# A change to a kernel

A Trainium2 kernel in raw Bass. Each change is traced through the code before it is run; then its result is given, and at the end why.

## The inputs

From the reference program:

~~~python
kernel_name = 'mk_decoder_postln_d1_seqx_r4_3b62a7'
~~~

The reference program's inputs, by name, type and shape:

~~~text
x: float32 [16, 256, 512]
ctx_2048: float32 [16, 256, 512]
L0_attn_Wq: float32 [3, 512, 512]
L0_attn_Wk: float32 [3, 512, 512]
L0_attn_Wv: float32 [3, 512, 512]
L0_attn_fc_w: float32 [512, 512]
L0_attn_fc_b: float32 [512]
L0_xattn_gamma: float32 []
L0_ffn_W_up: float32 [2048, 512]
L0_ffn_W_gate: float32 [2048, 512]
L0_ffn_W_down: float32 [512, 2048]
~~~

## The kernel

This version passes the check below. Parts that the changes do not touch are left out, as marked.

~~~python
from contextlib import ExitStack
import concourse.bass as bass
from concourse import mybir
F32 = mybir.dt.float32
F16 = mybir.dt.float16
ACT = mybir.ActivationFunctionType
ALU = mybir.AluOpType
AXX = mybir.AxisListType.X
RMAX = bass.bass_isa.ReduceOp.max
P = 128
EPS_LN = 1e-5
EPS_Q = 1e-8
class Signal:
    def __init__(self, sem, per, by=1):
        self.sem, self.per, self.by = sem, per, by
    def at(self, batch, count):
        return (batch * self.per + count) * self.by
def decoder_layer(nc, x, xT, ctx_n, ctx_t, wq, wk, wv, fcT, fcb, gamma, wu, wg, wd, out):
    B, N, E = x.shape
    H = wq.shape[0]
    F = wu.shape[1]
    KT = E // P
    MT = N // P
    DH = 32
    XH = N // DH
    HG = P // DH
    FT = F // P
    PAIRS = FT // 2
# ... lines 29 to 32 left out
    QS = 64.0
    KTOP = 4096.0
    MROW = 4096.0
# ... lines 36 to 39 left out
    XSC = 1.0 / (QS * KTOP * DH ** 0.5)
    DSC = 1.0 / (HS * X2S * X2S)
    BLOCKS = [("G", 0, 0), ("G", 0, 1), ("G", 1, 0), ("G", 1, 1), ("S", 0, 0), ("G", 2, 0), ("G", 2, 1),
              ("S", 1, 0), ("S", 2, 0)] + [("V", h, m) for h in range(H) for m in range(MT)]
    GV = [j for j, b in enumerate(BLOCKS) if b[0] != "S"]
    SB = [j for j, b in enumerate(BLOCKS) if b[0] == "S"]
# ... lines 46 to 54 stand in the diff
        def signal(name, per, by=1):
            return Signal(ctx.enter_context(nc.semaphore(name)), per, by)
        bank = {n: ctx.enter_context(nc.psum_tensor("bank_" + n, [P, 512], F32))
                for n in ("L0", "L1", "S0", "S1", "U", "G", "O", "T")}
        L = [bank["L0"], bank["L1"]]
        S = [bank["S0"], bank["S1"]]
# ... lines 61 to 66 left out
        stage = sb("stage", [P, 1024], F32)
        xTs = sb("xT_split", [P, 2, KT, N], F16)
        xn = sb("x_rows", [P, MT, E], F32)
# ... lines 70 to 73 left out
        ksplit = sb("key_split", [P, 2, MT, E], F16)
# ... lines 75 to 77 left out
        den = work_a[:, 5120:5632]
        x1 = work_b[:, 0:1024].rearrange("p (m e) -> p m e", m=MT)
        hl = work_b[:, 1024:2048].bitcast(F16).rearrange("p (s m e) -> p s m e", s=2, m=MT)
        Qst = work_b[:, 2048:4096].bitcast(F16).rearrange("p (h e) -> p h e", h=XH)
        Kst = work_b[:, 4096:6144].bitcast(F16).rearrange("p (h e) -> p h e", h=XH)
        Pe = work_c[:, 0:2048].rearrange("p (v e) -> p v e", v=HG)
        Psum = work_c[:, 2048:4096].rearrange("p (v e) -> p v e", v=HG)
        x2 = work_c[:, 4096:5120].rearrange("p (m e) -> p m e", m=MT)
        x2T = work_c[:, 5120:6144].bitcast(F16).rearrange("p (s k n) -> p s k n", s=2, k=KT)
        hs = work_c[:, 6144:7168].bitcast(F16).rearrange("p (b s e n) -> p b s e n", b=2, s=2, e=2)
        th = work_c[:, 7168:8192].rearrange("p (b e) -> p b e", b=2)
        ws = sb("weight_split", [P, 2, H, MT, N], F16)
        fcb_b = sb("fcb_b", [P, E], F32)
        gam = sb("gam", [P, 1], F32)
        ones = sb("ones", [P, P], F32)
# ... lines 93 to 100 stand in the diff
        sm = sb("exp_sum", [P, H, MT], F32)
        rs = sb("exp_sum_inv", [P, H, MT], F32)
        r4 = sb("weight_scale", [P, H, MT], F32)
# ... lines 104 to 107 left out
        sc = sb("scales", [P, 24], F32)
# ... lines 109 to 120 left out
        consts = signal("consts", 0)
# ... lines 122 to 142 left out
        xT_lo = signal("xT_lo", 1)
        xn_ld = signal("xn_ld", 1, 16)
        xb_rdy = signal("xb_rdy", 1)
# ... lines 146 to 154 left out
        w_lo = signal("w_lo", H)
        y1_rdy = signal("y1_rdy", MT)
# ... lines 157 to 183 stand in the diff
        y2_rdy = signal("y2_rdy", MT)
        x2_rdy = signal("x2_rdy", 1)
        x2_hi = signal("x2_hi", 1)
        x2_lo = signal("x2_lo", 1)
        xt_mm = signal("xt_mm", 2)
        xt_ev = signal("xt_ev", 2)
# ... lines 190 to 194 left out
        h_hi = signal("h_hi", PAIRS)
        h_lo = signal("h_lo", PAIRS)
        dn_mm = signal("dn_mm", PAIRS)
        y3_rdy = signal("y3_rdy", MT)
        out_rdy = signal("out_rdy", 1)
        out_st = signal("out_st", 1, 16)
# ... lines 201 to 203 left out
        ln_rs = [signal(f"ln_rs{r}", 1) for r in range(3)]
# ... lines 205 to 218 stand in the diff
        ring_of = lambda n: ring[SLOT[n]]
        @block.sync
        def _(sp):
            sp.dma_start(fcb_b[:, :], fcb.partition_broadcast(P)).then_inc(small_ld.sem, 16)
# ... lines 223 to 248 left out
            for n in range(7, 10):
# ... lines 250 to 257 stand in the diff
                    sp.dma_start(keys_t[:, :, :], ctx_t[b].rearrange("(k p) n -> p k n", p=P)).then_inc(
# ... lines 259 to 305 stand in the diff
        @block.gpsimd
        def _(pool):
# ... lines 308 to 313 stand in the diff
            pool.wait_ge(consts.sem, consts.at(0, 5))
            for t in (id16, id32):
                g.affine_select(out=t[:, :], in_=t[:, :], compare_op=ALU.not_equal, fill=1.0, base=0,
                                pattern=[[-1, P]], channel_multiplier=1).then_inc(consts.sem, 1)
            def all_max(rdy, done, dst, src, b, k=1):
                pool.wait_ge(rdy.sem, rdy.at(b, k))
                if not isinstance(b, int):
                    g.tensor_tensor(pause_c if rdy is am_c_rdy else pause_x, mhalf[:, 0:1], mhalf[:, 0:1],
                                    ALU.add)
                g.partition_all_reduce(dst, src, P, RMAX).then_inc(done.sem, 1)
            def rstd_of(r, b):
                pool.wait_ge(ln_ag[r].sem, ln_ag[r].at(b, MT))
                g.tensor_tensor(ve[r][:, :], mv[r][:, :, 1], eps[:, :], ALU.add).then_inc(ln_ve[r].sem, 1)
                pool.wait_ge(ln_ve[r].sem, ln_ve[r].at(b, 1))
                g.tensor_tensor(rstd[r][:, :], ve[r][:, :], mhalf[:, :], ALU.pow).then_inc(ln_rs[r].sem, 1)
            all_max(am_w_rdy, amr_w_rdy, amr_w, am_w, 0, 1)
# ... lines 330 to 342 stand in the diff
                        n = u * HG + v
                        pool.wait_ge(s2_exp.sem, s2_exp.at(b, n + 1))
                        if lt == 0:
                            if v == 0:
                                pool.wait_ge(den_mm.sem, den_mm.at(b, grp))
                            g.tensor_tensor(Psum[:, v, :], Pe[:, v, :], ones[:, 0:1].to_broadcast([P, E]),
                                            ALU.mult).then_inc(p_add.sem, 1)
                        else:
# ... lines 351 to 369 stand in the diff
            a = nc.scalar
            def tiles_ab(first):
# ... lines 372 to 377 left out
            def split_hi(dst, n):
                act.wait_ge(sw_rdy.sem, sw_rdy.at(0, n + 1))
                a.activation(dst[:, 0].rearrange("p h k e -> p (h k e)"), work_b[:, :], ACT.Copy,
                             scale=s_w).then_inc(ab_hi.sem, 1)
            def xT_split_hi(b):
                act.wait_ge(xs_step.sem, xs_step.at(b, 5))
                a.activation(xTs[:, 0].rearrange("p k n -> p (k n)"), stage[:, :], ACT.Copy,
                             scale=s_x).then_inc(xT_hi.sem, 1)
            tiles_ab(0)
            split_hi(A, 0)
# ... lines 388 to 394 stand in the diff
                    for m in range(MT):
# ... lines 396 to 408 stand in the diff
                            act.wait_ge(bias_rdy.sem, bias_rdy.at(i, h + 1))
                            if h == 2:
                                act.wait_ge(w_lo.sem, w_lo.at(i, 1))
                            for mt in range(MT):
                                last = a.activation(we[:, h % 2, mt, :], L[j % 2][:, mt * N:mt * N + N], ACT.Exp,
                                                    bias=nb[:, h, mt:mt + 1], scale=esc,
                                                    accum_out=sm[:, h, mt:mt + 1])
                            last.then_inc(e_done.sem, 1)
                        else:
                            dst = (Gs[:, h % 2, 0, 2 * m:2 * m + 2, :].rearrange("p k n -> p (k n)")
                                   if kind == "G" else Vs[:, 0, h, m, :])
# ... lines 420 to 433 stand in the diff
                def exps(u, v):
                    n = u * HG + v
# ... lines 436 to 442 stand in the diff
                            act.wait_ge(xsc_rdy.sem, xsc_rdy.at(b, 1))
                        exps(u, 0)
                        exps(u, 1)
                    if ffn:
# ... lines 447 to 452 stand in the diff
                    if ffn:
                        act.wait_ge(p_rdy.sem, p_rdy.at(f, u + 1))
                        a.activation(hs[:, u % 2, 0].rearrange("p e n -> p (e n)"), th[:, u % 2, :],
                                     ACT.Copy).then_inc(h_hi.sem, 1)
                    if u == 1 and att:
                        act.wait_ge(x1_rdy.sem, x1_rdy.at(i, 1))
                        if ffn:
                            act.wait_ge(xt_mm.sem, xt_mm.at(f, 2))
# ... lines 461 to 473 stand in the diff
            t_ = nc.tensor
            pe.wait_ge(consts.sem, consts.at(0, 7))
# ... lines 476 to 497 left out
            def split_products(dst, terms):
                for n, (lhs, rhs) in enumerate(terms):
# ... lines 500 to 516 stand in the diff
                        if pend:
                            s1(pend.pop(0))
                    if att:
# ... lines 520 to 539 left out
                            pe.wait_ge(gv_lo.sem, gv_lo.at(i, GV.index(BLOCKS.index(("G", h, 1))) + 1))
# ... lines 541 to 545 left out
                        else:
                            last = split_products(bk[:, :], [
                                (xTs[:, pl, k, m * P:(m + 1) * P], Bm[:, pr, h, k, :])
                                for pl, pr in PARTS for k in range(KT)])
# ... lines 550 to 560 stand in the diff
                            for mt in range(MT):
                                c0 = k * N + mt * P
# ... lines 563 to 573 stand in the diff
                    for n in range(MT):
                        j = NBLK + n
                        split_products(L[j % 2][:, :], [
                            (ws[:, pl, h, m, n * P:(n + 1) * P], Vs[:, pr, h, m, :])
                            for h in range(H) for m in range(MT) for pl, pr in PARTS]).then_inc(l_mm.sem, 1)
# ... lines 579 to 603 stand in the diff
                        if att:
                            pe.wait_ge(y1_rdy.sem, y1_rdy.at(i, MT))
                        pe.wait_ge(y3_rdy.sem, y3_rdy.at(f - 1, MT))
                    for n in range(MT):
                        for e in range(2):
                            for s in range(2):
                                last = t_.matmul(L[n][:, :], hs[:, u % 2, s, e, n * P:(n + 1) * P],
# ... lines 611 to 613 left out
                def pv(u):
# ... lines 615 to 619 left out
                    pe.wait_ge(s2_exp.sem, s2_exp.at(b, HG * (u + 1)))
                    for v in range(HG):
                        c0 = grp * P + v * DH
# ... lines 623 to 650 stand in the diff
            v_ = nc.vector
# ... lines 652 to 656 left out
            def x_absmax(b):
                dve.wait_ge(xT_ld.sem, xT_ld.at(b, 1))
                v_.tensor_reduce(am_x, stage[:, :], AXX, ALU.max, apply_absolute_value=True).then_inc(
                    am_x_rdy.sem, 1)
# ... lines 661 to 669 left out
            def x_lo(b):
                dve.wait_ge(xT_hi.sem, xT_hi.at(b, 1))
                v_.scalar_tensor_tensor(xTs[:, 1].rearrange("p k n -> p (k n)"), stage[:, :], s_x,
                                        xTs[:, 0].rearrange("p k n -> p (k n)"), ALU.mult,
                                        ALU.subtract).then_inc(xT_lo.sem, 1)
# ... lines 675 to 707 left out
            def ln_stats(r, b, src):
                for m in range(MT):
                    v_.bn_stats(bst[r][:, m, :], src[:, m, :]).then_inc(ln_st[r].sem, 1)
                dve.wait_ge(ln_st[r].sem, ln_st[r].at(b, MT))
                v_.memset(pause, 0.0)
                for m in range(MT):
                    v_.bn_aggr(mv[r][:, m, :], bst[r][:, m, :]).then_inc(ln_ag[r].sem, 1)
            def ln_apply(r, b, dst, src):
                dve.wait_ge(ln_rs[r].sem, ln_rs[r].at(b, 1))
                for m in range(MT):
                    last = v_.tensor_scalar(dst[:, m, :], src[:, m, :], mv[r][:, m, 0:1], rstd[r][:, m:m + 1],
                                            ALU.subtract, ALU.mult)
                return last
# ... lines 721 to 730 left out
            v_.memset(Kst[96:98, :, :], MROW).then_inc(krow.sem, 1)
            step(v_.tensor_scalar(half_u, mean_w[:, 0:1], 0.5 / X2S, None, ALU.mult))
# ... lines 733 to 739 stand in the diff
                    v_.reciprocal(rs[:, h, :], sm[:, h, :]).then_inc(sum_inv.sem, 1)
                    dve.wait_ge(sum_inv.sem, sum_inv.at(i, h + 1))
                    v_.tensor_scalar(r4[:, h, :], rs[:, h, :], WTOP, None, ALU.mult).then_inc(wsc_rdy.sem, 1)
                def weight_lo(h):
                    dve.wait_ge(w_hi.sem, w_hi.at(i, h + 1))
                    for m in range(MT):
# ... lines 746 to 751 stand in the diff
                    if att:
                        bk = L[j % 2]
                        if kind == "S":
# ... lines 755 to 760 left out
                        else:
# ... lines 762 to 764 left out
                            v_.scalar_tensor_tensor(lo, bk[:, :], DOWN, hi, ALU.mult,
                                                    ALU.subtract).then_inc(gv_lo.sem, 1)
                        if j - 1 in SB:
                            weight_scale(SB.index(j - 1))
# ... lines 769 to 793 stand in the diff
                        dve.wait_ge(l_mm.sem, l_mm.at(i, NBLK + n + 1))
                        v_.scalar_tensor_tensor(xn[:, n, :], L[(NBLK + n) % 2][:, :], asc, xn[:, n, :], ALU.mult,
                                                ALU.add).then_inc(y1_rdy.sem, 1)
                    dve.wait_ge(y1_rdy.sem, y1_rdy.at(i, MT))
                    ln_stats(0, i, xn)
                def pair_t(u):
                    dve.wait_ge(th_rdy.sem, th_rdy.at(f, u + 1))
                    v_.scalar_tensor_tensor(th[:, u % 2, :], th[:, u % 2, :], 1.0, bank["U"][:, :], ALU.add,
                                            ALU.mult).then_inc(t_rdy.sem, 1)
                def pair_p(u):
                    dve.wait_ge(g_mm.sem, g_mm.at(f, u + 1))
# ... lines 805 to 877 stand in the diff
    import numpy as np
# ... lines 879 to 897 left out
~~~

## The check

Each version is built for the chip and then run in the instruction-level simulator with its race detector on. The run must end, and the outputs must be finite and agree with the reference within bounds. A version can fail by a data race, a semaphore race, a deadlock, NaN or inf, wrong values, a read of memory that it has not written, or a refusal by the build. The simulator fills memory that was never written with NaN and refuses most reads of bytes that still belong to an earlier tile.

## Change 1, to the kernel above

~~~diff
--- before.py
+++ after.py
@@ -46,9 +46,8 @@
     NBLK = len(BLOCKS)
     NGV = len(GV)
     TILES = XH * KT
-    S1_FROM = 4
-    s1_of = {j: range(3 * (j - S1_FROM), min(3 * (j - S1_FROM) + 3, TILES)) for j in range(S1_FROM, NBLK)}
-    assert s1_of[NBLK - 1].stop == TILES
+    GT = TILES // MT
+    s1_of = {j: range(GT * j // NBLK, GT * (j + 1) // NBLK) for j in range(NBLK)}
     with ExitStack() as ctx:
         def sb(name, shape, dt):
             return ctx.enter_context(nc.sbuf_tensor(name, shape, dt))
@@ -93,8 +92,9 @@
         id16 = sb("id16", [P, P], F16)
         id32 = sb("id32", [P, P], F32)
         mhalf = sb("mhalf", [P, MT], F32)
+        mone = sb("mone", [P, 1], F32)
         eps = sb("eps", [P, MT], F32)
-        nm = sb("neg_max_rows", [TILES, 2, P], F16)
+        nm = sb("neg_max_rows", [GT, MT, 2, P], F16)
         xmx = sb("cross_max", [P, TILES], F32)
         cm = sb("col_max", [P, H, MT], F32)
         nb = sb("exp_bias", [P, H, MT], F32)
@@ -157,27 +157,28 @@
         x1_rdy = signal("x1_rdy", 1)
         q_hi = signal("q_hi", 1)
         q_lo = signal("q_lo", 1)
-        q_st = signal("q_st", 3 * HG, 16)
+        q_st = [signal(f"q_st{g}", 3 * HG, 16) for g in range(MT)]
         c_ld = signal("c_ld", 1, 16)
         am_c_rdy = signal("am_c_rdy", 1)
         amr_c_rdy = signal("amr_c_rdy", 1)
         cs_step = signal("cs_step", 3)
         k_hi = signal("k_hi", 1)
         k_lo = signal("k_lo", 1)
-        k_st = signal("k_st", 3 * HG, 16)
+        k_st = [signal(f"k_st{g}", 3 * HG, 16) for g in range(MT)]
         ct_ld = signal("ct_ld", 1, 16)
         xsc_rdy = signal("xsc_rdy", 1)
         s1_mm = signal("s1_mm", TILES)
         s1_max = signal("s1_max", TILES)
-        nt_mm = signal("nt_mm", 1)
-        nm_hi = signal("nm_hi", 1)
-        nm_lo = signal("nm_lo", 1)
-        nm_st = signal("nm_st", 2, 16)
+        nt_mm = signal("nt_mm", MT)
+        nm_hi = signal("nm_hi", MT)
+        nm_lo = signal("nm_lo", MT)
+        nm_st = signal("nm_st", 2 * MT, 16)
         s2_mm = signal("s2_mm", TILES)
         s2_exp = signal("s2_exp", TILES)
         p_add = signal("p_add", TILES)
         pv_mm = signal("pv_mm", 8)
         den_mm = signal("den_mm", MT)
+        den_ev = signal("den_ev", MT)
         den_inv = signal("den_inv", MT)
         o_read = signal("o_read", MT)
         x1_copy = signal("x1_copy", 1)
@@ -205,14 +206,13 @@
         block = ctx.enter_context(nc.Block())
         pause, pause_x, pause_c = (sc[:, n:n + 1] for n in (18, 19, 20))
         def run_stages(eng, stage_of):
-            stage_of(0, True, False, False, True)
-            stage_of(1, True, True, False, True)
-            stage_of(2, True, True, True, True)
+            flags = lambda i: (i < B, 1 <= i <= B, 2 <= i <= B + 1, i + 1 < B, i >= 3)
+            for i in range(3):
+                stage_of(i, *flags(i))
             with eng.Fori(3, B - 1) as i:
-                stage_of(i, True, True, True, True)
-            stage_of(B - 1, True, True, True, False)
-            stage_of(B, False, True, True, False)
-            stage_of(B + 1, False, False, True, False)
+                stage_of(i, *flags(3))
+            for i in range(B - 1, B + 3):
+                stage_of(i, *flags(i))
         SEQ = [(wq, 0), (wk, 0), (wq, 1), (wk, 1), (wq, 2), (wk, 2), (fcT, None), (wv, 0), (wv, 1), (wv, 2)]
         SLOT = [0, 1, 2, 0, 1, 2, 0, 1, 2, 1]
         SLOT_READ = {3: KT, 4: KT, 5: 2 * KT, 6: 2 * KT, 7: 3 * KT, 8: 3 * KT, 9: 4 * KT}
@@ -250,8 +250,8 @@
                 load_w(n)
             for c in range(4):
                 load_f(2, c)
-            def stages(i, att, cross, ffn, nxt):
-                b = i - 1
+            def stages(i, att, cross, ffn, nxt, last_out):
+                b, f = i - 1, i - 2
                 if cross:
                     sp.wait_ge(consts.sem, 7)
                     sp.wait_ge(pv_mm.sem, pv_mm.at(b - 1, 8))
@@ -259,47 +259,41 @@
                         ct_ld.sem, 16)
                 if att:
                     sp.wait_ge(consts.sem, 7)
+                    sp.wait_ge(xT_lo.sem, xT_lo.at(i, 1))
+                    sp.dma_start(stage[:, :].rearrange("p (m e) -> p m e", m=MT),
+                                 ctx_n[i].rearrange("(m p) e -> p m e", p=P)).then_inc(c_ld.sem, 16)
+                if last_out:
+                    sp.wait_ge(consts.sem, 7)
+                    sp.wait_ge(out_rdy.sem, out_rdy.at(i - 3, 1))
+                    sp.dma_start(out[i - 3].rearrange("(m p) e -> p m e", p=P), x2[:, :, :]).then_inc(
+                        out_st.sem, 16)
+                if att:
+                    sp.wait_ge(consts.sem, 7)
                     sp.wait_ge(x1_copy.sem, x1_copy.at(i - 1, 1))
                     sp.dma_start(xn[:, :, :], x[i].rearrange("(m p) e -> p m e", p=P)).then_inc(xn_ld.sem, 16)
                 if nxt:
                     sp.wait_ge(consts.sem, 7)
-                    sp.wait_ge(k_lo.sem, k_lo.at(i - 1, 1))
-                    sp.wait_ge(consts.sem, 7)
-                    sp.wait_ge(xT_lo.sem, xT_lo.at(i, 1))
+                    sp.wait_ge(k_lo.sem, k_lo.at(i, 1))
                     sp.dma_start(stage[:, :].rearrange("p (k n) -> p k n", k=KT),
                                  xT[i + 1].rearrange("(k p) n -> p k n", p=P)).then_inc(xT_ld.sem, 16)
                 if cross:
-                    for s in range(2):
-                        sp.wait_ge(consts.sem, 7)
-                        sp.wait_ge((nm_hi, nm_lo)[s].sem, (nm_hi, nm_lo)[s].at(b, 1))
-                        sp.dma_start(Qst[96 + s:97 + s, :, :].rearrange("p h (t c) -> p (h t) c", c=P),
-                                     nm[:, s, :]).then_inc(nm_st.sem, 16)
+                    for grp in range(MT):
+                        for s in range(2):
+                            rdy = (nm_hi, nm_lo)[s]
+                            sp.wait_ge(rdy.sem, rdy.at(b, grp + 1))
+                            sp.dma_start(Qst[96 + s:97 + s, HG * grp:HG * (grp + 1), :].rearrange(
+                                "p h (t c) -> p (h t) c", c=P), nm[:, grp, s, :]).then_inc(nm_st.sem, 16)
                 if att:
-                    if nxt:
-                        sp.wait_ge(consts.sem, 7)
-                        sp.wait_ge(xT_lo.sem, xT_lo.at(i + 1, 1))
-                    else:
-                        sp.wait_ge(consts.sem, 7)
-                        sp.wait_ge(k_lo.sem, k_lo.at(i - 1, 1))
-                    sp.dma_start(stage[:, :].rearrange("p (m e) -> p m e", m=MT),
-                                 ctx_n[i].rearrange("(m p) e -> p m e", p=P)).then_inc(c_ld.sem, 16)
-                    if cross:
-                        sp.wait_ge(consts.sem, 7)
-                        sp.wait_ge(s2_mm.sem, s2_mm.at(b, TILES))
-                    for src, dst, order, done, rdy in ((hl, Qst, (0, 1, 0), q_st, q_lo),
-                                                       (ksplit, Kst, (0, 0, 1), k_st, k_lo)):
-                        sp.wait_ge(consts.sem, 7)
-                        sp.wait_ge(rdy.sem, rdy.at(i, 1))
-                        for j, s in enumerate(order):
-                            for hd in range(HG):
-                                sp.dma_start(
-                                    dst[32 * j:32 * j + 32, :, :].rearrange("p (m v) e -> p v m e", v=HG)[:, hd],
-                                    src[32 * hd:32 * hd + 32, s, :, :]).then_inc(done.sem, 16)
-                if ffn:
-                    sp.wait_ge(consts.sem, 7)
-                    sp.wait_ge(out_rdy.sem, out_rdy.at(i - 2, 1))
-                    sp.dma_start(out[i - 2].rearrange("(m p) e -> p m e", p=P), x2[:, :, :]).then_inc(
-                        out_st.sem, 16)
+                    for grp in range(MT):
+                        if cross:
+                            sp.wait_ge(s2_mm.sem, s2_mm.at(b, GT * (grp + 1)))
+                        for src, dst, order, done, rdy in ((ksplit, Kst, (0, 0, 1), k_st[grp], k_lo),
+                                                           (hl, Qst, (0, 1, 0), q_st[grp], q_lo)):
+                            sp.wait_ge(rdy.sem, rdy.at(i, 1))
+                            for j, s in enumerate(order):
+                                for hd in range(HG):
+                                    sp.dma_start(dst[32 * j:32 * j + 32, HG * grp + hd, :],
+                                                 src[32 * hd:32 * hd + 32, s, grp, :]).then_inc(done.sem, 16)
             run_stages(sp, stages)
             sp.wait_ge(consts.sem, 7)
             sp.wait_ge(out_st.sem, out_st.at(B - 1, 1))
@@ -308,6 +302,7 @@
             g = nc.gpsimd
             g.memset(ones[:, :], 1.0).then_inc(consts.sem, 1)
             g.memset(mhalf[:, :], -0.5).then_inc(consts.sem, 1)
+            g.memset(mone[:, :], -1.0)
             g.memset(eps[:, :], EPS_LN).then_inc(consts.sem, 1)
             g.memset(id16[:, :], 0.0).then_inc(consts.sem, 1)
             g.memset(id32[:, :], 0.0).then_inc(consts.sem, 1)
@@ -330,13 +325,12 @@
             all_max(am_x_rdy, amr_x_rdy, amr_x, am_x, 0)
             all_max(am_w_rdy, amr_w_rdy, amr_w, am_w, 0, 2)
             pool.wait_ge(small_ld.sem, small_ld.at(0, 2))
-            def stages(i, att, cross, ffn, nxt):
-                b = i - 1
-                if att:
-                    pool.wait_ge(xn_ld.sem, xn_ld.at(i, 1))
-                    g.tensor_tensor(xn[:, :, :], xn[:, :, :],
-                                    fcb_b[:, :].rearrange("p (a e) -> p a e", a=1).to_broadcast([P, MT, E]),
-                                    ALU.add).then_inc(xb_rdy.sem, 1)
+            def stages(i, att, cross, ffn, nxt, last_out):
+                b, f = i - 1, i - 2
+                def denom_inv(batch, grp):
+                    pool.wait_ge(den_ev.sem, den_ev.at(batch, grp + 1))
+                    g.tensor_tensor(den, den, mone[:, 0:1].to_broadcast([P, E]), ALU.pow).then_inc(
+                        den_inv.sem, 1)
                 def add_tiles(u):
                     lt, grp = u % KT, u // KT
                     for v in range(HG):
@@ -351,19 +345,33 @@
                             pool.wait_ge(p_add.sem, p_add.at(b, n - HG + 1))
                             g.tensor_tensor(Psum[:, v, :], Psum[:, v, :], Pe[:, v, :],
                                             ALU.add).then_inc(p_add.sem, 1)
+                def pair_lo(u):
+                    pool.wait_ge(h_hi.sem, h_hi.at(f, u + 1))
+                    g.tensor_tensor(hs[:, u % 2, 1].rearrange("p e n -> p (e n)"), th[:, u % 2, :],
+                                    hs[:, u % 2, 0].rearrange("p e n -> p (e n)"),
+                                    ALU.subtract).then_inc(h_lo.sem, 1)
+                if ffn:
+                    denom_inv(f, 1)
+                    rstd_of(1, f)
+                if last_out:
+                    rstd_of(2, i - 3)
+                if att:
+                    all_max(am_c_rdy, amr_c_rdy, amr_c, am_c, i)
+                    pool.wait_ge(xn_ld.sem, xn_ld.at(i, 1))
+                    g.tensor_tensor(xn[:, :, :], xn[:, :, :],
+                                    fcb_b[:, :].rearrange("p (a e) -> p a e", a=1).to_broadcast([P, MT, E]),
+                                    ALU.add).then_inc(xb_rdy.sem, 1)
                 for u in range(8):
                     if u == 1 and att:
                         rstd_of(0, i)
-                    if u == 2 and nxt:
+                    if u == 5 and nxt:
                         all_max(am_x_rdy, amr_x_rdy, amr_x, am_x, i + 1)
-                    if u == 5 and att:
-                        all_max(am_c_rdy, amr_c_rdy, amr_c, am_c, i)
+                    if u == 4 and cross:
+                        denom_inv(b, 0)
                     if cross:
                         add_tiles(u)
-                if ffn:
-                    rstd_of(2, i - 2)
-                if cross:
-                    rstd_of(1, b)
+                    if ffn:
+                        pair_lo(u)
             run_stages(pool, stages)
         @block.scalar
         def _(act):
@@ -388,7 +396,7 @@
             tiles_ab(H * KT)
             split_hi(Bm, 1)
             xT_split_hi(0)
-            def stages(i, att, cross, ffn, nxt):
+            def stages(i, att, cross, ffn, nxt, last_out):
                 b, f = i - 1, i - 2
                 def weight_hi(h):
                     act.wait_ge(wsc_rdy.sem, wsc_rdy.at(i, h + 1))
@@ -396,13 +404,10 @@
                         last = a.activation(ws[:, 0, h, m, :], we[:, h % 2, m, :], ACT.Copy,
                                             scale=r4[:, h, m:m + 1])
                     last.then_inc(w_hi.sem, 1)
+                def denom_copy(batch, grp):
+                    act.wait_ge(den_mm.sem, den_mm.at(batch, grp + 1))
+                    a.activation(den, bank["T"][:, :], ACT.Copy).then_inc(den_ev.sem, 1)
                 for j, (kind, h, m) in enumerate(BLOCKS):
-                    if cross and j == 2:
-                        act.wait_ge(q_lo.sem, q_lo.at(b, 1))
-                        if ffn:
-                            act.wait_ge(x2_rdy.sem, x2_rdy.at(f, 1))
-                        a.activation(x1[:, :, :].rearrange("p m e -> p (m e)"),
-                                     xn[:, :, :].rearrange("p m e -> p (m e)"), ACT.Copy).then_inc(x1_copy.sem, 1)
                     if att:
                         act.wait_ge(l_mm.sem, l_mm.at(i, j + 1))
                         if kind == "S":
@@ -420,14 +425,28 @@
                             a.activation(dst, L[j % 2][:, :], ACT.Copy, scale=DOWN).then_inc(gv_hi.sem, 1)
                         if j - 1 in SB:
                             weight_hi(SB.index(j - 1))
-                    if ffn and j == 3:
+                    if ffn and j == 0:
+                        denom_copy(f, 1)
+                    if ffn and j == 6:
                         act.wait_ge(x2_rdy.sem, x2_rdy.at(f, 1))
-                        act.wait_ge(q_st.sem, q_st.at(b, 3 * HG)) if cross else None
+                        if cross:
+                            for grp in range(MT):
+                                act.wait_ge(q_st[grp].sem, q_st[grp].at(b, 3 * HG))
                         a.activation(hl[:, 0].rearrange("p m e -> p (m e)"),
                                      x2[:, :, :].rearrange("p m e -> p (m e)"), ACT.Copy,
                                      scale=X2S).then_inc(x2_hi.sem, 1)
-                    if ffn and j in (7, 9):
-                        s = (j - 7) // 2
+                    if cross and j == 7:
+                        act.wait_ge(q_lo.sem, q_lo.at(b, 1))
+                        a.activation(x1[:, :, :].rearrange("p m e -> p (m e)"),
+                                     xn[:, :, :].rearrange("p m e -> p (m e)"), ACT.Copy).then_inc(x1_copy.sem, 1)
+                    if att and j == 8:
+                        act.wait_ge(cs_step.sem, cs_step.at(i, 3))
+                        for grp in range(MT):
+                            act.wait_ge(k_st[grp].sem, k_st[grp].at(i - 1, 3 * HG))
+                        a.activation(ksplit[:, 0].rearrange("p m e -> p (m e)"), stage[:, :], ACT.Copy,
+                                     scale=s_c).then_inc(k_hi.sem, 1)
+                    if ffn and j in (10, 12):
+                        s = (j - 10) // 2
                         act.wait_ge(xt_mm.sem, xt_mm.at(f, s + 1))
                         a.activation(x2T[:, s].rearrange("p k n -> p (k n)"), T16, ACT.Copy).then_inc(
                             xt_ev.sem, 1)
@@ -436,7 +455,7 @@
                     act.wait_ge(s2_mm.sem, s2_mm.at(b, n + 1))
                     if n >= HG:
                         act.wait_ge(p_add.sem, p_add.at(b, n - HG + 1))
-                    a.activation(Pe[:, v, :], S[n % 2][:, :], ACT.Exp, scale=xsc).then_inc(s2_exp.sem, 1)
+                    a.activation(Pe[:, v, :], S[0][:, :], ACT.Exp, scale=xsc).then_inc(s2_exp.sem, 1)
                 for u in range(8):
                     if cross:
                         if u == 0:
@@ -447,6 +466,8 @@
                         act.wait_ge(u_mm.sem, u_mm.at(f, u + 1))
                         a.activation(th[:, u % 2, :], bank["U"][:, :], ACT.Tanh, scale=half_u).then_inc(
                             th_rdy.sem, 1)
+                    if u == KT and cross:
+                        denom_copy(b, 0)
                     if cross:
                         exps(u, 2)
                         exps(u, 3)
@@ -461,13 +482,8 @@
                         a.activation(hl[:, 0].rearrange("p m e -> p (m e)"),
                                      xn[:, :, :].rearrange("p m e -> p (m e)"), ACT.Copy,
                                      scale=QS).then_inc(q_hi.sem, 1)
-                    if u == 3 and nxt:
+                    if u == 6 and nxt:
                         xT_split_hi(i + 1)
-                    if u == 6 and att:
-                        act.wait_ge(cs_step.sem, cs_step.at(i, 3))
-                        act.wait_ge(k_st.sem, k_st.at(i - 1, 3 * HG))
-                        a.activation(ksplit[:, 0].rearrange("p m e -> p (m e)"), stage[:, :], ACT.Copy,
-                                     scale=s_c).then_inc(k_hi.sem, 1)
             run_stages(act, stages)
         @block.tensor
         def _(pe):
@@ -500,17 +516,33 @@
                     last = t_.matmul(dst, lhs, rhs, start=(n == 0), stop=(n == len(terms) - 1))
                 return last
             PARTS = ((0, 0), (0, 1), (1, 0))
-            def stages(i, att, cross, ffn, nxt):
+            def stages(i, att, cross, ffn, nxt, last_out):
                 b, f = i - 1, i - 2
                 def s1(t):
                     h, qt = t // KT, t % KT
-                    if t == 0:
-                        pe.wait_ge(q_st.sem, q_st.at(b, 3 * HG))
-                        pe.wait_ge(k_st.sem, k_st.at(b, 3 * HG))
-                    if t >= 2:
-                        pe.wait_ge(s1_max.sem, s1_max.at(b, t - 1))
-                    t_.matmul(S[t % 2][:, :], Qst[0:96, h, qt * P:(qt + 1) * P], Kst[0:96, h, :], start=True,
+                    if t % GT == 0:
+                        grp = t // GT
+                        pe.wait_ge(q_st[grp].sem, q_st[grp].at(b, 3 * HG))
+                        pe.wait_ge(k_st[grp].sem, k_st[grp].at(b, 3 * HG))
+                    if t:
+                        pe.wait_ge(s1_max.sem, s1_max.at(b, t))
+                    t_.matmul(S[1][:, :], Qst[0:96, h, qt * P:(qt + 1) * P], Kst[0:96, h, :], start=True,
                               stop=True).then_inc(s1_mm.sem, 1)
+                def max_rows(grp):
+                    pe.wait_ge(s1_max.sem, s1_max.at(b, GT * (grp + 1)))
+                    if grp:
+                        pe.wait_ge(nm_lo.sem, nm_lo.at(b, 1))
+                    elif ffn:
+                        pe.wait_ge(xt_ev.sem, xt_ev.at(f, 2))
+                    t_.transpose(bank["T"][0:GT, 0:P], xmx[:, GT * grp:GT * (grp + 1)],
+                                 id32[:, :]).then_inc(nt_mm.sem, 1)
+                def denom(batch, grp):
+                    pe.wait_ge(p_add.sem, p_add.at(batch, (grp + 1) * GT))
+                    pe.wait_ge(nm_lo.sem, nm_lo.at(batch, MT))
+                    for v in range(HG):
+                        last = t_.matmul(bank["T"][v * DH:(v + 1) * DH, :], ones[:, 0:DH], Psum[:, v, :],
+                                         start=True, stop=True, skip_group_check=True)
+                    last.then_inc(den_mm.sem, 1)
                 for j, (kind, h, m) in enumerate(BLOCKS):
                     pend = list(s1_of.get(j, ())) if cross else []
                     def s1_next():
@@ -550,11 +582,14 @@
                         last.then_inc(l_mm.sem, 1)
                     while pend:
                         s1_next()
-                    if ffn and j in (5, 8):
-                        s = (j - 5) // 3
-                        pe.wait_ge((x2_hi, x2_lo)[s].sem, (x2_hi, x2_lo)[s].at(f, 1))
+                    if ffn and j == 0:
+                        denom(f, 1)
+                    if ffn and j in (9, 11):
+                        s = (j - 9) // 2
+                        rdy = (x2_hi, x2_lo)[s]
+                        pe.wait_ge(rdy.sem, rdy.at(f, 1))
                         if s == 0:
-                            pe.wait_ge(den_inv.sem, den_inv.at(b - 1, MT))
+                            pe.wait_ge(den_ev.sem, den_ev.at(f, MT))
                         else:
                             pe.wait_ge(xt_ev.sem, xt_ev.at(f, 1))
                         for k in range(KT):
@@ -563,11 +598,7 @@
                                 last = t_.transpose(T16[:, c0:c0 + P], hl[:, s, mt, k * P:(k + 1) * P], id16[:, :])
                         last.then_inc(xt_mm.sem, 1)
                 if cross:
-                    pe.wait_ge(s1_max.sem, s1_max.at(b, TILES))
-                    if ffn:
-                        pe.wait_ge(xt_ev.sem, xt_ev.at(f, 2))
-                    pe.wait_ge(den_inv.sem, den_inv.at(b - 1, MT))
-                    t_.transpose(bank["T"][0:TILES, 0:P], xmx[:, :], id32[:, :]).then_inc(nt_mm.sem, 1)
+                    max_rows(0)
                 if att:
                     pe.wait_ge(w_lo.sem, w_lo.at(i, H))
                     pe.wait_ge(gv_lo.sem, gv_lo.at(i, NGV))
@@ -579,25 +610,31 @@
                 def s2(u, v):
                     n = u * HG + v
                     h, lt = HG * (u // KT) + v, u % KT
-                    if n == 0:
-                        pe.wait_ge(nm_st.sem, nm_st.at(b, 2))
+                    if n % GT == 0:
+                        pe.wait_ge(nm_st.sem, nm_st.at(b, 2 * (n // GT + 1)))
                         pe.wait_ge(krow.sem, krow.at(0, 1))
-                    if n >= 2:
-                        pe.wait_ge(s2_exp.sem, s2_exp.at(b, n - 1))
-                    t_.matmul(S[n % 2][:, :], Kst[0:98, h, lt * P:(lt + 1) * P], Qst[0:98, h, :], start=True,
+                    if n:
+                        pe.wait_ge(s2_exp.sem, s2_exp.at(b, n))
+                    t_.matmul(S[0][:, :], Kst[0:98, h, lt * P:(lt + 1) * P], Qst[0:98, h, :], start=True,
                               stop=True).then_inc(s2_mm.sem, 1)
                 def hidden(u, W, dst, done, free):
                     for e in range(2):
+                        v = 2 * (dst is bank["G"]) + e
                         if ffn:
                             if e == 0:
                                 pe.wait_ge(free.sem, free.at(f, u))
                             cols = slice((2 * u + e) * P, (2 * u + e + 1) * P)
-                            last = split_products(dst[:, e * N:(e + 1) * N], [
-                                (W[:, k, cols], x2T[:, s, k, :]) for s in range(2) for k in range(KT)])
-                            if e == 1:
-                                last.then_inc(done.sem, 1)
-                        if cross:
-                            s2(u, 2 * (dst is bank["G"]) + e)
+                        for s in range(2):
+                            if ffn:
+                                for k in range(KT):
+                                    last = t_.matmul(dst[:, e * N:(e + 1) * N], W[:, k, cols], x2T[:, s, k, :],
+                                                     start=(s == 0 and k == 0), stop=(s == 1 and k == KT - 1))
+                                if e == 1 and s == 1:
+                                    last.then_inc(done.sem, 1)
+                            if cross and s == 1:
+                                s2(u, v)
+                            if cross and s == 0 and u < KT:
+                                s1(GT + HG * u + v)
                 def down(u):
                     pe.wait_ge(h_lo.sem, h_lo.at(f, u + 1))
                     if u == 0:
@@ -623,28 +660,21 @@
                         last = t_.matmul(bank["O"][v * DH:(v + 1) * DH, :], keys_t[:, lt, c0:c0 + DH], Pe[:, v, :],
                                          start=(lt == 0), stop=(lt == KT - 1), skip_group_check=True)
                     last.then_inc(pv_mm.sem, 1)
-                def denom(grp):
-                    pe.wait_ge(p_add.sem, p_add.at(b, (grp + 1) * KT * HG))
-                    (pe.wait_ge(den_inv.sem, den_inv.at(b, 1)) if grp else pe.wait_ge(nm_lo.sem, nm_lo.at(b, 1)))
-                    for v in range(HG):
-                        last = t_.matmul(bank["T"][v * DH:(v + 1) * DH, :], ones[:, 0:DH], Psum[:, v, :],
-                                         start=True, stop=True, skip_group_check=True)
-                    last.then_inc(den_mm.sem, 1)
                 if ffn:
                     pe.wait_ge(xt_ev.sem, xt_ev.at(f, 2))
                 for u in range(8):
                     hidden(u, Wu, bank["U"], u_mm, t_rdy)
-                    if u == 4 and cross:
-                        denom(0)
+                    if u == KT and cross:
+                        denom(b, 0)
                     hidden(u, Wg, bank["G"], g_mm, p_rdy)
                     if ffn and u:
                         down(u - 1)
                     if cross:
+                        if u == KT - 1:
+                            max_rows(1)
                         pv(u)
                 if ffn:
                     down(PAIRS - 1)
-                if cross:
-                    denom(1)
             run_stages(pe, stages)
         @block.vector
         def _(dve):
@@ -733,7 +763,7 @@
             step(v_.tensor_tensor(gd, mean_w[:, 1:2], mean_w[:, 2:3], ALU.mult))
             step(v_.tensor_scalar(gd, gd, mean_w[:, 0:1], DSC, ALU.mult, ALU.mult))
             dve.wait_ge(small_ld.sem, small_ld.at(0, 2))
-            def stages(i, att, cross, ffn, nxt):
+            def stages(i, att, cross, ffn, nxt, last_out):
                 b, f = i - 1, i - 2
                 def weight_scale(h):
                     dve.wait_ge(e_done.sem, e_done.at(i, h + 1))
@@ -746,6 +776,26 @@
                         last = v_.scalar_tensor_tensor(ws[:, 1, h, m, :], we[:, h % 2, m, :], r4[:, h, m:m + 1],
                                                        ws[:, 0, h, m, :], ALU.mult, ALU.subtract)
                     last.then_inc(w_lo.sem, 1)
+                def cross_max(t):
+                    dve.wait_ge(s1_mm.sem, s1_mm.at(b, t + 1))
+                    v_.tensor_reduce(xmx[:, t:t + 1], S[1][:, :], AXX, ALU.max).then_inc(s1_max.sem, 1)
+                def neg_max(grp):
+                    dve.wait_ge(nt_mm.sem, nt_mm.at(b, grp + 1))
+                    dve.wait_ge(nm_st.sem, nm_st.at(b - 1, 2 * MT))
+                    v_.tensor_scalar(nm[:, grp, 0, :], bank["T"][0:GT, 0:P], -1.0 / MROW, None,
+                                     ALU.mult).then_inc(nm_hi.sem, 1)
+                    dve.wait_ge(nm_hi.sem, nm_hi.at(b, grp + 1))
+                    v_.scalar_tensor_tensor(nm[:, grp, 1, :], bank["T"][0:GT, 0:P], -1.0 / MROW,
+                                            nm[:, grp, 0, :], ALU.mult, ALU.subtract).then_inc(nm_lo.sem, 1)
+                def cross_out(batch, grp):
+                    dve.wait_ge(den_inv.sem, den_inv.at(batch, grp + 1))
+                    dve.wait_ge(pv_mm.sem, pv_mm.at(batch, KT * (grp + 1)))
+                    v_.tensor_tensor(den, bank["O"][:, :], den, ALU.mult).then_inc(o_read.sem, 1)
+                    dve.wait_ge(o_read.sem, o_read.at(batch, grp + 1))
+                    if grp == 0:
+                        dve.wait_ge(x1_copy.sem, x1_copy.at(batch, 1))
+                    v_.scalar_tensor_tensor(x1[:, grp, :], den, gam[:, 0:1], x1[:, grp, :], ALU.mult,
+                                            ALU.add).then_inc(y2_rdy.sem, 1)
                 if cross:
                     v_.tensor_scalar(xsc, amr_c, XSC, None, ALU.mult).then_inc(xsc_rdy.sem, 1)
                 for j, (kind, h, m) in enumerate(BLOCKS):
@@ -769,25 +819,42 @@
                         if j - 2 in SB:
                             weight_lo(SB.index(j - 2))
                     if cross:
-                        for t in s1_of.get(j, ()):
-                            dve.wait_ge(s1_mm.sem, s1_mm.at(b, t + 1))
-                            v_.tensor_reduce(xmx[:, t:t + 1], S[t % 2][:, :], AXX, ALU.max).then_inc(
-                                s1_max.sem, 1)
+                        for t in s1_of[j]:
+                            cross_max(t)
+                    if last_out and j == 0:
+                        ln_stats(2, i - 3, x2)
                     if ffn and j == 1:
+                        cross_out(f, 1)
+                    if ffn and j == 2:
+                        dve.wait_ge(y2_rdy.sem, y2_rdy.at(f, MT))
+                        ln_stats(1, f, x1)
+                    if last_out and j == 2:
+                        ln_apply(2, i - 3, x2, x2).then_inc(out_rdy.sem, 1)
+                    if att and j == 3:
+                        dve.wait_ge(c_ld.sem, c_ld.at(i, 1))
+                        v_.tensor_reduce(am_c, stage[:, :], AXX, ALU.max, apply_absolute_value=True).then_inc(
+                            am_c_rdy.sem, 1)
+                    if ffn and j == 5:
                         dve.wait_ge(out_st.sem, out_st.at(f - 1, 1))
                         ln_apply(1, f, x2, x1).then_inc(x2_rdy.sem, 1)
-                    if ffn and j == 4:
+                    if att and j == 6:
+                        dve.wait_ge(amr_c_rdy.sem, amr_c_rdy.at(i, 1))
+                        v_.tensor_scalar(amr_c, amr_c, 1e-30, None, ALU.max).then_inc(cs_step.sem, 1)
+                        dve.wait_ge(cs_step.sem, cs_step.at(i, 1))
+                        v_.reciprocal(inv_c, amr_c).then_inc(cs_step.sem, 1)
+                        dve.wait_ge(cs_step.sem, cs_step.at(i, 2))
+                        v_.tensor_scalar(s_c, inv_c, KTOP, None, ALU.mult).then_inc(cs_step.sem, 1)
+                    if ffn and j == 8:
                         dve.wait_ge(x2_hi.sem, x2_hi.at(f, 1))
                         v_.scalar_tensor_tensor(hl[:, 1], x2[:, :, :], X2S, hl[:, 0], ALU.mult,
                                                 ALU.subtract).then_inc(x2_lo.sem, 1)
+                    if att and j == 10:
+                        dve.wait_ge(k_hi.sem, k_hi.at(i, 1))
+                        v_.scalar_tensor_tensor(ksplit[:, 1].rearrange("p m e -> p (m e)"), stage[:, :], s_c,
+                                                ksplit[:, 0].rearrange("p m e -> p (m e)"), ALU.mult,
+                                                ALU.subtract).then_inc(k_lo.sem, 1)
                 if cross:
-                    dve.wait_ge(nt_mm.sem, nt_mm.at(b, 1))
-                    dve.wait_ge(nm_st.sem, nm_st.at(b - 1, 2))
-                    v_.tensor_scalar(nm[:, 0, :], bank["T"][0:TILES, 0:P], -1.0 / MROW, None,
-                                     ALU.mult).then_inc(nm_hi.sem, 1)
-                    dve.wait_ge(nm_hi.sem, nm_hi.at(b, 1))
-                    v_.scalar_tensor_tensor(nm[:, 1, :], bank["T"][0:TILES, 0:P], -1.0 / MROW, nm[:, 0, :],
-                                            ALU.mult, ALU.subtract).then_inc(nm_lo.sem, 1)
+                    neg_max(0)
                 if att:
                     dve.wait_ge(xb_rdy.sem, xb_rdy.at(i, 1))
                     for n in range(MT):
@@ -805,73 +872,39 @@
                     dve.wait_ge(t_rdy.sem, t_rdy.at(f, u + 1))
                     v_.scalar_tensor_tensor(th[:, u % 2, :], th[:, u % 2, :], HS / 2, bank["G"][:, :], ALU.mult,
                                             ALU.mult).then_inc(p_rdy.sem, 1)
-                def pair_lo(u):
-                    dve.wait_ge(h_hi.sem, h_hi.at(f, u + 1))
-                    v_.tensor_tensor(hs[:, u % 2, 1].rearrange("p e n -> p (e n)"), th[:, u % 2, :],
-                                     hs[:, u % 2, 0].rearrange("p e n -> p (e n)"),
-                                     ALU.subtract).then_inc(h_lo.sem, 1)
-                def cross_out(grp):
-                    dve.wait_ge(den_mm.sem, den_mm.at(b, grp + 1))
-                    v_.reciprocal(den[:, :], bank["T"][:, :]).then_inc(den_inv.sem, 1)
-                    dve.wait_ge(den_inv.sem, den_inv.at(b, grp + 1))
-                    dve.wait_ge(pv_mm.sem, pv_mm.at(b, KT * (grp + 1)))
-                    v_.tensor_tensor(den[:, :], bank["O"][:, :], den[:, :], ALU.mult).then_inc(o_read.sem, 1)
-                    dve.wait_ge(o_read.sem, o_read.at(b, grp + 1))
-                    if grp == 0:
-                        dve.wait_ge(x1_copy.sem, x1_copy.at(b, 1))
-                    v_.scalar_tensor_tensor(x1[:, grp, :], den[:, :], gam[:, 0:1], x1[:, grp, :], ALU.mult,
-                                            ALU.add).then_inc(y2_rdy.sem, 1)
                 for u in range(8):
+                    def maxes(first):
+                        if cross and u < KT:
+                            for v in range(first, first + 2):
+                                cross_max(GT + HG * u + v)
+                    maxes(0)
                     if ffn:
                         pair_t(u)
-                    if u == 4 and cross:
-                        cross_out(0)
+                    if u == KT and cross:
+                        cross_out(b, 0)
                     if u == 1 and att:
                         ln_apply(0, i, xn, xn).then_inc(x1_rdy.sem, 1)
-                    if u == 1 and nxt:
-                        x_absmax(i + 1)
                     if u == 2 and att:
                         dve.wait_ge(q_hi.sem, q_hi.at(i, 1))
                         v_.scalar_tensor_tensor(hl[:, 1], xn[:, :, :], QS, hl[:, 0], ALU.mult,
                                                 ALU.subtract).then_inc(q_lo.sem, 1)
-                    if u == 3 and nxt:
+                    if u == 5 and nxt:
                         x_scales(i + 1)
-                    if u == 4 and nxt:
-                        x_lo(i + 1)
-                    if u == 5 and att:
-                        dve.wait_ge(c_ld.sem, c_ld.at(i, 1))
-                        v_.tensor_reduce(am_c, stage[:, :], AXX, ALU.max, apply_absolute_value=True).then_inc(
-                            am_c_rdy.sem, 1)
-                    if u == 6 and att:
-                        dve.wait_ge(amr_c_rdy.sem, amr_c_rdy.at(i, 1))
-                        v_.tensor_scalar(amr_c, amr_c, 1e-30, None, ALU.max).then_inc(cs_step.sem, 1)
-                        dve.wait_ge(cs_step.sem, cs_step.at(i, 1))
-                        v_.reciprocal(inv_c, amr_c).then_inc(cs_step.sem, 1)
-                        dve.wait_ge(cs_step.sem, cs_step.at(i, 2))
-                        v_.tensor_scalar(s_c, inv_c, KTOP, None, ALU.mult).then_inc(cs_step.sem, 1)
+                    maxes(2)
                     if ffn:
                         pair_p(u)
-                        pair_lo(u)
-                    if u == 7 and att:
-                        dve.wait_ge(k_hi.sem, k_hi.at(i, 1))
-                        v_.scalar_tensor_tensor(ksplit[:, 1].rearrange("p m e -> p (m e)"), stage[:, :], s_c,
-                                                ksplit[:, 0].rearrange("p m e -> p (m e)"), ALU.mult,
-                                                ALU.subtract).then_inc(k_lo.sem, 1)
+                    if u == 4 and nxt:
+                        x_absmax(i + 1)
+                    if u == 6 and nxt:
+                        x_lo(i + 1)
+                    if u == KT - 1 and cross:
+                        neg_max(1)
                 if ffn:
                     dve.wait_ge(dn_mm.sem, dn_mm.at(f, PAIRS))
                     for n in range(MT):
                         v_.scalar_tensor_tensor(x2[:, n, :], L[n][:, :], gd, x2[:, n, :], ALU.mult,
                                                 ALU.add).then_inc(y3_rdy.sem, 1)
-                if cross:
-                    cross_out(1)
-                if ffn:
                     dve.wait_ge(y3_rdy.sem, y3_rdy.at(f, MT))
-                    ln_stats(2, f, x2)
-                if cross:
-                    dve.wait_ge(y2_rdy.sem, y2_rdy.at(b, MT))
-                    ln_stats(1, b, x1)
-                if ffn:
-                    ln_apply(2, f, x2, x2).then_inc(out_rdy.sem, 1)
             run_stages(dve, stages)
 def kernel(x, ctx_2048, L0_attn_Wq, L0_attn_Wk, L0_attn_Wv, L0_attn_fc_w, L0_attn_fc_b, L0_xattn_gamma,
            L0_ffn_W_up, L0_ffn_W_gate, L0_ffn_W_down):
~~~

### Trace

1. Hunks, in order.
- `s1_of`: GT = TILES // MT; tiles 0..GT-1 spread over the NBLK blocks.
- New `mone`; `nm` becomes [GT, MT, 2, P].
- `q_st`, `k_st` become lists; `nt_mm`, `nm_hi`, `nm_lo` count MT; `nm_st` counts 2*MT; `den_ev` is new.
- `run_stages`: stages 0..B+2, new flag `last_out`.
- SP: context load, output store and Q/K reshuffles reordered, split by group.
- Pool: `mone` memset, `denom_inv`, `pair_lo`; `rstd_of` and `all_max` moved.
- ACT: `denom_copy`; `x1_copy`, `x2_hi`, `k_hi` and `x2T` moved; exps read S[0].
- PE: s1 uses S[1], s2 uses S[0]; second half of s1 runs in the pair loop; `max_rows(grp)`, `denom(batch, grp)`.
- DVE: `cross_max`, `neg_max`, `cross_out(batch, grp)`; `cross_out(…, 1)`, `ln_stats(1)`, `ln_stats(2)` go into the next stage; context scaling moves into the blocks.

2. Sizes. `work_b[:, 0:1024]` with m = MT and banks of 512 fit E = 512, KT = 4, MT = 2, N = 256, XH = 8, TILES = 32, GT = 16, HG = 4. With H = 3, NBLK = 9 + 6 = 15. Blocks give s1 tiles 0..15: j=0 gives range(0,1), j=14 range(14,16). The pair loop gives `s1(GT + HG * u + v)`: u=0 gives 16..19, u=3 gives 28..31. All 32 are covered once, and DVE's `maxes` uses the same indices.

3. `mone` carries no increment. Is it written before Pool's `pow` reads it? The later `eps` memset increments `consts`, and Pool waits for 5. Each Q7 core does its share in order, so the completion of `eps` on all cores covers `mone`. `consts` still ends at 7.

4. `nm` to Qst: destination [1, 16, 128], source [16, 128], with tile h*4+qt on both sides. Could group 1's DMA fill the count that s2(0) waits for, `nm_st.at(b, 2)`? Its issue needs `nm_hi.at(b, 2)`, hence `max_rows(1)`, which PE issues at u=3 after passing that wait. No mixing there.

5. Score banks. S[1]: s1(t) waits `s1_max.at(b, t)`; for t=0 the previous batch's `max_rows(1)` already waited for 32. S[0]: s2(n) waits `s2_exp.at(b, n)`; for n=0 the previous `pv(7)` waited for 32. Bank T: `denom(f,1)` needs p_add 32, and Pool passed `den_ev.at(b,1)` at u=4 before its later adds, so the group 0 copy has finished. The x2 transposes wait `den_ev.at(f, MT)`, `max_rows(0)` waits `xt_ev`, `max_rows(1)` waits `nm_lo` 1, and `denom(b,0)` waits `nm_lo` 2. Bank T is chained throughout.

6. `hl` at stage 1, with no ffn: ACT's q_hi waits only `x1_rdy`. Are the group 1 `q_st` DMAs of batch 0 finished reading? `x1_rdy` comes at u=1 after `maxes(0)` at u=0, which needed s1(16), and PE waited `q_st[1]` before that. In stages 2..B, ACT waits both groups of `q_st` at j=6. Ordered.

7. `den`. ACT's copy for (f,1) overwrites what `cross_out(f,0)` read. In stage 1 ACT's `xT_split_hi` at u=6 waits `xs_step`, which DVE increments at u=5, after `cross_out` at u=4; with ffn, `p_rdy` does the same. The copy for (b,0) follows `nm_lo` 2, issued after `cross_out(f,1)`. Covered.

8. `th`/`hs` with `pair_lo` on Pool: ACT's tanh(u) waits `u_mm` of u+1. PE ran `down(u-2)` before that, which waits `h_lo.at(f, u-1)`. Covered.

9. SP cycle check. The c_ld wait `xT_lo(i)` comes from the previous stage; out_rdy at DVE j=2, x1_copy at ACT j=7, k_lo at DVE j=10, and the nm waits at the end of the blocks and u=3 follow in queue order. DVE j=5 needs `out_st.at(f - 1, 1)`, issued after j=2. Pool's start order (den_ev, ln_ag 1, ln_ag 2, am_c) matches DVE's j=0..3. No cycle appears.

10. The removed tail of DVE. The old stage ended with `cross_out(1)`, whose `den_mm.at(b, 2)` wait implied p_add 32, and so ACT's exp 32. Which later DVE write lived on that? The first DVE instruction of a cross stage is `v_.tensor_scalar(xsc, amr_c, XSC, None, ALU.mult)`. ACT reads `xsc` in every `a.activation(Pe[:, v, :], S[0][:, :], ACT.Exp, scale=xsc)`. The new `cross_out(f, 1)` comes at j=1, after this write.

11. With ffn the stage still ends on `dn_mm.at(f, PAIRS)`. PE issues `down(7)` after `pv(7)`, which waits `s2_exp.at(b, 32)`; so stages 2..B are ordered.

12. Stage 1 has flags att, cross, no ffn, nxt. DVE's waits there: u=0..3 maxes and `neg_max(1)`; u=4 `cross_out(0, 0)` and `x_absmax(2)`; u=5 `x_scales(2)`; u=6 `x_lo(2)`, waiting `xT_hi.at(2, 1)`. At u=7 `maxes` is off (u ≥ KT), and `pair_t`, `pair_p` and the `dn_mm` block are off. DVE then enters stage 2 and writes `xsc` at once.

13. What does `xT_hi(2)` cover? ACT issues `xT_split_hi(2)` at the end of u=6, after exps(6,0..3), tiles 24..27. exps(7,0..3), tiles 28..31 of batch 0, follow it, each behind `s2_mm` and `p_add`. No DVE wait reaches them before the stage 2 write. `xsc_rdy` orders only the write before the readers of the next batch. The engines run independent streams, as the Trainium skill's architecture page says, so program position on DVE gives nothing against ACT.

14. Could `xsc` be two slots? Its definition is left out, but one name serves every batch, including the traced loop, and nothing indexes it. So DVE's write for batch 1 is unordered with ACT's scale reads for batch 0, in the same [P,1] bytes. `amr_c` for batch 1 was ready at j=6 of stage 1, so nothing delays the write.

15. Weighing: layouts, banks, counters and queue orders hold on the printed lines. The open place is `xsc` between stages 1 and 2, where the removed den_mm wait was the only order and no ffn wait replaces it. It is met on every schedule as a missing order, before any wrong score could reach an output. The forecast is that the race detector reports a data race on `xsc`.

Verdict before the run: it fails with a data race (chance of passing: 12 in 100).

### Result

The version failed with a data race.

~~~text
RaceCondition: Single-core race (core 0)
READ(scales) without proper synchronization with prior op WRITE(scales) which is DVE instruction #215, but this READ is only synchronized with DVE instructions through #213.
Prior Instruction I-7737 : DVE TensorScalarPtr out=[dt.float32@scales_set+11:[[24, 128], [1, 1]]] in=[dt.float32@scales_set+8:[[24, 128], [1, 1]], 0.0000006743495761743044] op0=AluOpType.mult reverse0=False op1=AluOpType.bypass reverse1=False apply_transpose=False is_tensor_scalar_addr=False is_scalar_tensor_tensor=False is_tensor_tensor_scan=False negate_second_output=False  update:S[xsc_rdy]++1
Current Instruction I-1554 : ACT Activation wait:S[p_add]>=25 out=[dt.float32@work_c_set:[[8192, 128], [1, 512]]] in=[dt.float32@bank_S0_set:[[512, 128], [1, 512]], 0, dt.float32@scales_set+11:[[24, 128], [1, 1]], 0] func=ActivationFunctionType.Exp  update:S[s2_exp]++1
~~~

## Trying a fix

Steps 10 to 14 found it. The WRITE is DVE #215, `scales` column 11, updating `xsc_rdy`. The ACT READ waits `p_add` >= 25, hence n = 28 of batch 0, the first tile of `exps(7, 0)`. The write has to wait for the previous batch's 32 `s2_exp` increments.

~~~diff
--- before.py
+++ after.py
@@ -798,4 +798,5 @@
                                             ALU.add).then_inc(y2_rdy.sem, 1)
                 if cross:
+                    dve.wait_ge(s2_exp.sem, s2_exp.at(b - 1, TILES))
                     v_.tensor_scalar(xsc, amr_c, XSC, None, ALU.mult).then_inc(xsc_rdy.sem, 1)
                 for j, (kind, h, m) in enumerate(BLOCKS):
~~~

The wait orders every read of `xsc` in batch b - 1 before its rewrite; for batch 0 the count is zero. The awaited exps need PE and Pool work of the previous stage only, whose DVE inputs are already issued, so no cycle appears. The printed reuse of `den`, `x1`, `x2`, `hl` and `nm` looks ordered. The remaining risk is a later race, from stage 2 on, that the first report hid, perhaps in left-out lines. Chance of passing: 82 in 100.

The patched version passed the check.

The run confirms the wait before the rewrite of `xsc`; no second fault showed, and no chip ran the patched version. It cures the fault: DVE cannot enter stage 2's blocks while `exps(7, 0)` to `exps(7, 3)` of batch 0 run, an overlap given up. From stage 3 on `dn_mm` already gives this order. "first tile of `exps(7, 0)`" is wrong: that call runs one tile. "PE and Pool work" leaves out SP's `nm_st` DMAs.

## Why change 1 failed

An engine's overwrite of reused memory must be ordered after another engine's last read of the old value; the race detector's message names such a write and read, both on `scales_set+11`, with no order between them. In the passing kernel `cross_out(1)` stood in the tail of DVE's stage: its `den_mm` wait needed `p_add` 32 and thereby exp 32. The Trainium skill's architecture page says that engines synchronize only through semaphores, so a chip could scale batch 0's tiles 28 to 31 by batch 1's factor (not run).

The trace in hindsight. Steps 10 to 13 decided it. Step 9 is false where it says that Pool's order "(den_ev, ln_ag 1, ln_ag 2, am_c) matches DVE's j=0..3": DVE runs `ln_stats(2, i - 3, x2)` at j=0, `cross_out(f, 1)` at j=1 and `ln_stats(1, f, x1)` at j=2, so the two statistics come in the other order. No cycle follows, since both precede `ln_apply(2, …)`.

Step 10 is loose where it says that the old stage ended with `cross_out(1)`: `ln_stats(1, b, x1)` and, with ffn, `ln_stats(2, f, x2)` and `ln_apply(2, f, x2, x2)` came after it, which leaves the argument as it is. Step 12's list of waits leaves out `ln_rs` at u=1 and `q_hi` at u=2, neither of which reaches `exps(7, 0)`. Step 14 rested on the left-out definition of `xsc`; the message's shared `scales_set+11` settles it. Step 15 is false where it calls the removed `den_mm` wait the only order: the same `cross_out(1)` also waited for `pv_mm` 8, and `pv(7)` waits `s2_exp` 32. Both waits left the tail together, so the verdict stands. Step 7 rested on left-out `x_scales`.

To carry over. When a stage-ending block moves into the next stage, list what its waits proved and check each write into reused memory before its new place, especially in the prologue stage where other waits are switched off by flags.
